# Splitting two of the seven first-layer pair contractions into three float32r passes with high and low halves of weights and products

A Trainium2 kernel in raw Bass, reviewed for correctness before it was run.

## The reference

~~~python
import numpy as np
import jax
import jax.numpy as jnp
def _softmax(x, axis=-1):
    return jax.nn.softmax(x, axis=axis)
def _gelu(x):
    return jax.nn.gelu(x, approximate=True)
def _silu(x):
    return jax.nn.silu(x)
def _sigmoid(x):
    return jax.nn.sigmoid(x)
def _layernorm(x, axis=-1, eps=1e-05):
    m = jnp.mean(x, axis=axis, keepdims=True)
    v = jnp.var(x, axis=axis, keepdims=True)
    return (x - m) / jnp.sqrt(v + eps)
def _scatter_add(tgt, idx, src, axis=0):
    return tgt.at[idx].add(src)
def _segment_sum(src, seg, n):
    return jax.ops.segment_sum(src, seg, n)
kernel_name = 'mk_dlrm_tower_d1_rec_r8_0f9653'
def setup_inputs(seed: int=0):
    np.random.seed(seed)
    _w = jnp.asarray
    def _rec_inputs():
        import jax
        import jax.numpy as jnp
        _tk = jax.random.key(seed)
        dense_ctx = jax.random.normal(jax.random.fold_in(_tk, 190), (2048, 16), jnp.float32)
        ids = jnp.stack([jax.random.randint(jax.random.fold_in(_tk, 200 + f), (2048,), 0, v, jnp.int32) for f, v in enumerate([125000, 12500, 1000, 12500, 12500, 125000, 125000, 1250, 1000, 125000, 1250, 12500, 12500, 125000, 1000, 12500, 1000, 125000, 1250, 12500, 1250, 12500, 1000, 1250, 1000, 12500, 125000, 1250, 1000, 12500, 125000, 125000, 1000, 1250, 1250, 12500, 1000, 12500, 125000])], axis=1)
        tbl_0 = 0.05 * jax.random.normal(jax.random.fold_in(_tk, 500 + 0), (125000, 16), jnp.float32)
        tbl_1 = 0.05 * jax.random.normal(jax.random.fold_in(_tk, 500 + 1), (12500, 16), jnp.float32)
        tbl_2 = 0.05 * jax.random.normal(jax.random.fold_in(_tk, 500 + 2), (1000, 16), jnp.float32)
        tbl_3 = 0.05 * jax.random.normal(jax.random.fold_in(_tk, 500 + 3), (12500, 16), jnp.float32)
        tbl_4 = 0.05 * jax.random.normal(jax.random.fold_in(_tk, 500 + 4), (12500, 16), jnp.float32)
        tbl_5 = 0.05 * jax.random.normal(jax.random.fold_in(_tk, 500 + 5), (125000, 16), jnp.float32)
        tbl_6 = 0.05 * jax.random.normal(jax.random.fold_in(_tk, 500 + 6), (125000, 16), jnp.float32)
        tbl_7 = 0.05 * jax.random.normal(jax.random.fold_in(_tk, 500 + 7), (1250, 16), jnp.float32)
        tbl_8 = 0.05 * jax.random.normal(jax.random.fold_in(_tk, 500 + 8), (1000, 16), jnp.float32)
        tbl_9 = 0.05 * jax.random.normal(jax.random.fold_in(_tk, 500 + 9), (125000, 16), jnp.float32)
        tbl_10 = 0.05 * jax.random.normal(jax.random.fold_in(_tk, 500 + 10), (1250, 16), jnp.float32)
        tbl_11 = 0.05 * jax.random.normal(jax.random.fold_in(_tk, 500 + 11), (12500, 16), jnp.float32)
        tbl_12 = 0.05 * jax.random.normal(jax.random.fold_in(_tk, 500 + 12), (12500, 16), jnp.float32)
        tbl_13 = 0.05 * jax.random.normal(jax.random.fold_in(_tk, 500 + 13), (125000, 16), jnp.float32)
        tbl_14 = 0.05 * jax.random.normal(jax.random.fold_in(_tk, 500 + 14), (1000, 16), jnp.float32)
        tbl_15 = 0.05 * jax.random.normal(jax.random.fold_in(_tk, 500 + 15), (12500, 16), jnp.float32)
        tbl_16 = 0.05 * jax.random.normal(jax.random.fold_in(_tk, 500 + 16), (1000, 16), jnp.float32)
        tbl_17 = 0.05 * jax.random.normal(jax.random.fold_in(_tk, 500 + 17), (125000, 16), jnp.float32)
        tbl_18 = 0.05 * jax.random.normal(jax.random.fold_in(_tk, 500 + 18), (1250, 16), jnp.float32)
        tbl_19 = 0.05 * jax.random.normal(jax.random.fold_in(_tk, 500 + 19), (12500, 16), jnp.float32)
        tbl_20 = 0.05 * jax.random.normal(jax.random.fold_in(_tk, 500 + 20), (1250, 16), jnp.float32)
        tbl_21 = 0.05 * jax.random.normal(jax.random.fold_in(_tk, 500 + 21), (12500, 16), jnp.float32)
        tbl_22 = 0.05 * jax.random.normal(jax.random.fold_in(_tk, 500 + 22), (1000, 16), jnp.float32)
        tbl_23 = 0.05 * jax.random.normal(jax.random.fold_in(_tk, 500 + 23), (1250, 16), jnp.float32)
        tbl_24 = 0.05 * jax.random.normal(jax.random.fold_in(_tk, 500 + 24), (1000, 16), jnp.float32)
        tbl_25 = 0.05 * jax.random.normal(jax.random.fold_in(_tk, 500 + 25), (12500, 16), jnp.float32)
        tbl_26 = 0.05 * jax.random.normal(jax.random.fold_in(_tk, 500 + 26), (125000, 16), jnp.float32)
        tbl_27 = 0.05 * jax.random.normal(jax.random.fold_in(_tk, 500 + 27), (1250, 16), jnp.float32)
        tbl_28 = 0.05 * jax.random.normal(jax.random.fold_in(_tk, 500 + 28), (1000, 16), jnp.float32)
        tbl_29 = 0.05 * jax.random.normal(jax.random.fold_in(_tk, 500 + 29), (12500, 16), jnp.float32)
        tbl_30 = 0.05 * jax.random.normal(jax.random.fold_in(_tk, 500 + 30), (125000, 16), jnp.float32)
        tbl_31 = 0.05 * jax.random.normal(jax.random.fold_in(_tk, 500 + 31), (125000, 16), jnp.float32)
        tbl_32 = 0.05 * jax.random.normal(jax.random.fold_in(_tk, 500 + 32), (1000, 16), jnp.float32)
        tbl_33 = 0.05 * jax.random.normal(jax.random.fold_in(_tk, 500 + 33), (1250, 16), jnp.float32)
        tbl_34 = 0.05 * jax.random.normal(jax.random.fold_in(_tk, 500 + 34), (1250, 16), jnp.float32)
        tbl_35 = 0.05 * jax.random.normal(jax.random.fold_in(_tk, 500 + 35), (12500, 16), jnp.float32)
        tbl_36 = 0.05 * jax.random.normal(jax.random.fold_in(_tk, 500 + 36), (1000, 16), jnp.float32)
        tbl_37 = 0.05 * jax.random.normal(jax.random.fold_in(_tk, 500 + 37), (12500, 16), jnp.float32)
        tbl_38 = 0.05 * jax.random.normal(jax.random.fold_in(_tk, 500 + 38), (125000, 16), jnp.float32)
        _rk = jax.random.fold_in(_tk, 7)
        W_top1 = 0.0606339 * jax.random.normal(jax.random.fold_in(_tk, 801), (272, 512), jnp.float32)
        W_top2 = 0.0441942 * jax.random.normal(jax.random.fold_in(_tk, 802), (512, 256), jnp.float32)
        W_top3 = 0.0625 * jax.random.normal(jax.random.fold_in(_tk, 803), (256, 1), jnp.float32)
        b_top1 = jnp.zeros((512,), jnp.float32)
        b_top2 = jnp.zeros((256,), jnp.float32)
        return (dense_ctx, ids, tbl_0, tbl_1, tbl_2, tbl_3, tbl_4, tbl_5, tbl_6, tbl_7, tbl_8, tbl_9, tbl_10, tbl_11, tbl_12, tbl_13, tbl_14, tbl_15, tbl_16, tbl_17, tbl_18, tbl_19, tbl_20, tbl_21, tbl_22, tbl_23, tbl_24, tbl_25, tbl_26, tbl_27, tbl_28, tbl_29, tbl_30, tbl_31, tbl_32, tbl_33, tbl_34, tbl_35, tbl_36, tbl_37, tbl_38, W_top1, b_top1, W_top2, b_top2, W_top3)
    dense_ctx, ids, tbl_0, tbl_1, tbl_2, tbl_3, tbl_4, tbl_5, tbl_6, tbl_7, tbl_8, tbl_9, tbl_10, tbl_11, tbl_12, tbl_13, tbl_14, tbl_15, tbl_16, tbl_17, tbl_18, tbl_19, tbl_20, tbl_21, tbl_22, tbl_23, tbl_24, tbl_25, tbl_26, tbl_27, tbl_28, tbl_29, tbl_30, tbl_31, tbl_32, tbl_33, tbl_34, tbl_35, tbl_36, tbl_37, tbl_38, W_top1, b_top1, W_top2, b_top2, W_top3 = _rec_inputs()
    def _L0_rec_setup():
        import jax, jax.numpy as jnp
        import numpy as np
        B, M, D = (1024, 39, 16)
        S1, S2 = (128, 128)
        def _cin_layer(x0, xk, W, b):
            out = jnp.einsum('bhd,bmd,shm->bsd', xk, x0, W) + b[None, :, None]
            return jax.nn.relu(out)
        key = jax.random.key(seed)
        k0, k1, k2 = jax.random.split(key, 3)
        x0 = jax.random.normal(k0, (B, M, D), dtype=jnp.float32)
        W1 = jax.random.normal(k1, (S1, M, M), dtype=jnp.float32) * 0.05
        b1 = jnp.zeros((S1,), dtype=jnp.float32)
        W2 = jax.random.normal(k2, (S2, S1, M), dtype=jnp.float32) * 0.05
        b2 = jnp.zeros((S2,), dtype=jnp.float32)
        return {'x0': x0, 'W1': W1, 'b1': b1, 'W2': W2, 'b2': b2}
    _L0_rec_all = _L0_rec_setup()
    _L0_rec_in = {k: v for k, v in _L0_rec_all.items() if k in ('W1', 'b1', 'W2', 'b2')}
    del _L0_rec_all
    return {'dense_ctx': dense_ctx, 'ids': ids, 'tbl_0': tbl_0, 'tbl_1': tbl_1, 'tbl_2': tbl_2, 'tbl_3': tbl_3, 'tbl_4': tbl_4, 'tbl_5': tbl_5, 'tbl_6': tbl_6, 'tbl_7': tbl_7, 'tbl_8': tbl_8, 'tbl_9': tbl_9, 'tbl_10': tbl_10, 'tbl_11': tbl_11, 'tbl_12': tbl_12, 'tbl_13': tbl_13, 'tbl_14': tbl_14, 'tbl_15': tbl_15, 'tbl_16': tbl_16, 'tbl_17': tbl_17, 'tbl_18': tbl_18, 'tbl_19': tbl_19, 'tbl_20': tbl_20, 'tbl_21': tbl_21, 'tbl_22': tbl_22, 'tbl_23': tbl_23, 'tbl_24': tbl_24, 'tbl_25': tbl_25, 'tbl_26': tbl_26, 'tbl_27': tbl_27, 'tbl_28': tbl_28, 'tbl_29': tbl_29, 'tbl_30': tbl_30, 'tbl_31': tbl_31, 'tbl_32': tbl_32, 'tbl_33': tbl_33, 'tbl_34': tbl_34, 'tbl_35': tbl_35, 'tbl_36': tbl_36, 'tbl_37': tbl_37, 'tbl_38': tbl_38, 'W_top1': W_top1, 'b_top1': b_top1, 'W_top2': W_top2, 'b_top2': b_top2, 'W_top3': W_top3, 'L0_rec_W1': _L0_rec_in['W1'], 'L0_rec_b1': _L0_rec_in['b1'], 'L0_rec_W2': _L0_rec_in['W2'], 'L0_rec_b2': _L0_rec_in['b2']}
def reference(dense_ctx, ids, tbl_0, tbl_1, tbl_2, tbl_3, tbl_4, tbl_5, tbl_6, tbl_7, tbl_8, tbl_9, tbl_10, tbl_11, tbl_12, tbl_13, tbl_14, tbl_15, tbl_16, tbl_17, tbl_18, tbl_19, tbl_20, tbl_21, tbl_22, tbl_23, tbl_24, tbl_25, tbl_26, tbl_27, tbl_28, tbl_29, tbl_30, tbl_31, tbl_32, tbl_33, tbl_34, tbl_35, tbl_36, tbl_37, tbl_38, W_top1, b_top1, W_top2, b_top2, W_top3, L0_rec_W1, L0_rec_b1, L0_rec_W2, L0_rec_b2):
    import jax
    import jax.numpy as jnp
    def _L0_rec_ref(x0, W1, b1, W2, b2):
        import jax, jax.numpy as jnp
        import numpy as np
        B, M, D = (1024, 39, 16)
        S1, S2 = (128, 128)
        def _cin_layer(x0, xk, W, b):
            out = jnp.einsum('bhd,bmd,shm->bsd', xk, x0, W) + b[None, :, None]
            return jax.nn.relu(out)
        x1 = _cin_layer(x0, x0, W1, b1)
        x2 = _cin_layer(x0, x1, W2, b2)
        p1 = x1.sum(axis=-1)
        p2 = x2.sum(axis=-1)
        return jnp.concatenate([p1, p2], axis=-1)
    e = jnp.stack([tbl_0[ids[:, 0]], tbl_1[ids[:, 1]], tbl_2[ids[:, 2]], tbl_3[ids[:, 3]], tbl_4[ids[:, 4]], tbl_5[ids[:, 5]], tbl_6[ids[:, 6]], tbl_7[ids[:, 7]], tbl_8[ids[:, 8]], tbl_9[ids[:, 9]], tbl_10[ids[:, 10]], tbl_11[ids[:, 11]], tbl_12[ids[:, 12]], tbl_13[ids[:, 13]], tbl_14[ids[:, 14]], tbl_15[ids[:, 15]], tbl_16[ids[:, 16]], tbl_17[ids[:, 17]], tbl_18[ids[:, 18]], tbl_19[ids[:, 19]], tbl_20[ids[:, 20]], tbl_21[ids[:, 21]], tbl_22[ids[:, 22]], tbl_23[ids[:, 23]], tbl_24[ids[:, 24]], tbl_25[ids[:, 25]], tbl_26[ids[:, 26]], tbl_27[ids[:, 27]], tbl_28[ids[:, 28]], tbl_29[ids[:, 29]], tbl_30[ids[:, 30]], tbl_31[ids[:, 31]], tbl_32[ids[:, 32]], tbl_33[ids[:, 33]], tbl_34[ids[:, 34]], tbl_35[ids[:, 35]], tbl_36[ids[:, 36]], tbl_37[ids[:, 37]], tbl_38[ids[:, 38]]], axis=1)
    z = _L0_rec_ref(e, L0_rec_W1, L0_rec_b1, L0_rec_W2, L0_rec_b2)
    z = z.reshape(z.shape[0], -1)
    h = jnp.concatenate([z, dense_ctx], axis=1)
    h = jnp.maximum(h @ W_top1 + b_top1, 0.0)
    h = jnp.maximum(h @ W_top2 + b_top2, 0.0)
    y = h @ W_top3
    return y
_drawn_inputs = setup_inputs
def setup_inputs(seed=0):
    import zlib
    import numpy as np
    out = dict(_drawn_inputs(seed))
    spreads = {'b_top1': (0.0, 0.1),
     'b_top2': (0.0, 0.1),
     'L0_rec_b1': (0.0, 0.1),
     'L0_rec_b2': (0.0, 0.1)}
    factors = {'tbl_0': 4.692,
     'tbl_1': 4.412,
     'tbl_2': 7.655,
     'tbl_3': 6.196,
     'tbl_4': 6.465,
     'tbl_5': 7.359,
     'tbl_6': 5.559,
     'tbl_7': 4.538,
     'tbl_8': 8.0,
     'tbl_9': 7.156,
     'tbl_10': 6.356,
     'tbl_11': 5.758,
     'tbl_12': 5.396,
     'tbl_14': 8.0,
     'tbl_15': 6.365,
     'tbl_16': 7.344,
     'tbl_17': 4.612,
     'tbl_18': 5.422,
     'tbl_19': 4.478,
     'tbl_20': 8.0,
     'tbl_21': 3.338,
     'tbl_22': 8.0,
     'tbl_23': 7.276,
     'tbl_24': 7.732,
     'tbl_25': 4.987,
     'tbl_26': 4.492,
     'tbl_27': 6.732,
     'tbl_28': 7.922,
     'tbl_29': 5.234,
     'tbl_30': 5.102,
     'tbl_31': 3.06,
     'tbl_32': 7.974,
     'tbl_33': 7.562,
     'tbl_34': 7.195,
     'tbl_35': 7.044,
     'tbl_36': 8.0,
     'tbl_37': 8.0,
     'tbl_38': 6.19,
     'tbl_13': 4.033}
    for name, (base, spread) in spreads.items():
        noise = np.random.default_rng([zlib.crc32(name.encode()), seed]).standard_normal(out[name].shape)
        drawn = base * np.exp(spread * noise) if base else spread * noise
        out[name] = jnp.asarray(drawn.astype(out[name].dtype))
    for name, factor in factors.items():
        out[name] = (out[name] * factor).astype(out[name].dtype)
    return out
~~~

## The kernel before

This version passed the check below.

~~~python
from contextlib import ExitStack
import concourse.bass as bass
from concourse import mybir
F32 = mybir.dt.float32
F32R = mybir.dt.float32r
I32 = mybir.dt.int32
ALU = mybir.AluOpType
ACT = mybir.ActivationFunctionType
AX = mybir.AxisListType
P = 128
M = 39
D = 16
S = 128
PER = P // M
KR = PER * M
SHIFT = [(0, 0, 0), (1, 4, 6), (3, 15, 14), (10, 20, 27), (0, 17)]
EDGES = [(0, 1), (0, 2), (1, 2), (0, 3), (1, 3), (2, 3), (0, 4)]
KT = len(EDGES)
USES = len(SHIFT)
KEPT = USES - 1
ROWS = [M * len(SHIFT[g]) for _, g in EDGES]
LOW = 64
XR = LOW + M
COUNTED = sorted(min((b - a) % M, (a - b) % M) for f, g in EDGES for a, b in zip(SHIFT[f], SHIFT[g]))
assert COUNTED == list(range((M + 1) // 2)), "every pair of fields once"
QUAD = 4
BANK = 4
NB = -(-M // BANK)
RING = 5
SLOTS = QUAD * NB
ACT_BANKS = (0, 3, 5, 7)
BLOCKS = [min(BANK, M - BANK * n) for n in range(NB)]
ACT_BLOCKS = [BLOCKS[n] if n in ACT_BANKS else 0 for n in range(NB)]
DVE_BLOCKS = [0 if n in ACT_BANKS else BLOCKS[n] for n in range(NB)]
NA = sum(ACT_BLOCKS)
NF = sum(DVE_BLOCKS)
ACT_UPTO = [sum(ACT_BLOCKS[:n + 1]) for n in range(NB)]
DVE_UPTO = [sum(DVE_BLOCKS[:n + 1]) for n in range(NB)]
LEAVES = NA + 1
ADDS = 5
SETS = 4
LAG = 2
PAIR = 2 * D
QUADS = PAIR // QUAD
PAIRB = PAIR * NB
EARLY = 8
SELECT = [1, 5, 12, 24]
MULTIPLY = [3 + 4 * t for t in range(KT)]
CONTRACT = [8 + 4 * t for t in range(KT)]
TURN, PLAIN, LOW0 = 28, 30, 31
RELU_X1, SPLIT_X1 = 33, 35
SUM_X1, SUM_X2 = 9, 17
TURN_Z2, COPY_Z2, LAYER1, RELU_H1 = 32, 32, 38, 38
LAYER2, RELU_H2, LAYER3, COPY_Y = 1, 1, 4, 4
ARRANGE = 10
GATHERS = [(M - 15) * d // EARLY for d in range(EARLY + 1)] + [M - 15 + 15 * (d - EARLY) // (D - EARLY) for d in range(EARLY + 1, D + 1)]
def cin_kernel(nc, tables, ids, dense_t, sel, w1a, w1b, b1, w2, b2, wt1, bt1, wt2, bt2, wt3, out):
    B = ids.shape[0]
    NBLK = B // P
    ITERS = NBLK // 2
    DN = dense_t.shape[0]
    N1 = wt1.shape[1] // P
    N2 = wt2.shape[1] // P
    with ExitStack() as ctx:
        def sb(name, shape, dt=F32):
            return ctx.enter_context(nc.sbuf_tensor(name, shape, dt))
        def sem(name):
            return ctx.enter_context(nc.semaphore(name))
        w2h = sb("w2h", [P, M * S], F32R)
        w2l = sb("w2l", [P, M * S], F32R)
        leaves = sb("leaves", [P, SETS, LEAVES, S])
        leaves_flat = leaves[:].rearrange("p a b c -> p (a b c)")
        w2f = leaves_flat[:, 0:M * S]
        w1c = sb("w1c", [P, KT, S])
        w1t = sb("w1t", [P, KT, S])
        ident = sb("ident", [P, P])
        b1c = sb("b1c", [P, 1])
        b2r = sb("b2r", [P, S])
        idx = sb("idx", [P, 2, M], I32)
        emb = sb("emb", [P, 2, M * D])
        x0 = sb("x0", [P, 2, D, KR])
        xs = sb("xs", [XR, QUAD * P], F32R)
        sels = sb("sels", [XR, KEPT * KR], F32R)
        self_ = sb("self", [XR, KEPT * KR])
        fac = sb("fac", [P, KEPT, QUAD * P])
        pair = sb("pair", [P, KT, QUAD * P])
        x1f = sb("x1f", [P, 2, QUAD * P])
        x1h = sb("x1h", [P, 2, QUAD * P], F32R)
        x1l = sb("x1l", [P, 2, QUAD * P], F32R)
        z1q = sb("z1q", [P, 2, QUAD, P])
        x2r = sb("x2r", [P, 2, QUAD, S])
        z2q = sb("z2q", [P, 2, QUAD, S])
        wt1s = sb("wt1s", [P, 3, N1 * P])
        wt2s = sb("wt2s", [P, N1, N2 * P])
        wt3s = sb("wt3s", [P, N2])
        bt1s = sb("bt1s", [P, N1])
        bt2s = sb("bt2s", [P, N2])
        dts = sb("dts", [DN, 2, P])
        z2t = sb("z2t", [S, P])
        h1 = sb("h1", [P, N1, P])
        h2 = sb("h2", [P, N2, P])
        yrow = sb("yrow", [1, 2, P])
        ps = ctx.enter_context(nc.psum_tensor("ps", [P, 8, 512], F32))
        TR, X1 = RING, RING + 2
        w1_in = sem("w1_in")
        b_in = sem("b_in")
        mlp_in = sem("mlp_in")
        w2_in = sem("w2_in")
        set_up = sem("set_up")
        w1_zero = sem("w1_zero")
        xs_zero = sem("xs_zero")
        w1_sum = sem("w1_sum")
        w2_high = sem("w2_high")
        w2_low = sem("w2_low")
        idx_in = [sem("idx_in0"), sem("idx_in1")]
        gathered = [sem("gathered0"), sem("gathered1")]
        x0_set = sem("x0_set")
        sel_in = sem("sel_in")
        sel_set = sem("sel_set")
        dense_in = [sem("dense_in0"), sem("dense_in1")]
        hi0_set = sem("hi0_set")
        lo0_set = sem("lo0_set")
        turned = sem("turned")
        fac_set = sem("fac_set")
        pair_set = sem("pair_set")
        x1_sum = sem("x1_sum")
        x1_set = sem("x1_set")
        high_set = sem("high_set")
        low_set = sem("low_set")
        z1q_set = sem("z1q_set")
        z1_set = sem("z1_set")
        bank_full = sem("bank_full")
        fma = sem("fma")
        scaled = sem("scaled")
        tree = sem("tree")
        x2_set = sem("x2_set")
        z2q_set = sem("z2q_set")
        z2_half = sem("z2_half")
        z2_set = sem("z2_set")
        m_turn = sem("m_turn")
        m_z2t = sem("m_z2t")
        m_h1 = sem("m_h1")
        m_r1 = sem("m_r1")
        m_h2 = sem("m_h2")
        m_r2 = sem("m_r2")
        m_y = sem("m_y")
        m_yc = sem("m_yc")
        y_out = [sem("y_out0"), sem("y_out1")]
        z1_half = sem("z1_half")
        MLP_LOADS = 6
        block = ctx.enter_context(nc.Block())
        def wait(eng, s, it, per, k):
            v = it * per + k
            if isinstance(v, int) and v <= 0:
                return
            eng.wait_ge(s, v)
        def iterations(eng, body):
            body(0, True, False)
            with eng.Fori(1, ITERS - 1) as it:
                body(it, False, False)
            body(ITERS - 1, False, True)
        out_rows = out.rearrange("(k b) a -> k (b a)", b=P)
        @block.sync
        def _(sp):
            for u in range(2):
                sp.dma_start(idx[:, u, :], ids[u * P:(u + 1) * P, :]).then_inc(idx_in[u], 16)
            sp.dma_start(self_[:, :], sel).then_inc(sel_in, 16)
            for u in range(2):
                sp.dma_start(dts[:, u, :], dense_t[:, u * P:(u + 1) * P]).then_inc(dense_in[u], 16)
            sp.dma_start(w1c[0:KR, :, :], w1a).then_inc(w1_in, 16)
            sp.wait_ge(w1_zero, 1)
            sp.dma_start(w1t[M:ROWS[-1], KT - 1, :], w1b[M:ROWS[-1], KT - 1, :]).then_inc(w1_in, 16)
            sp.dma_start(w1t[0:KR, 0:KT - 1, :], w1b[:, 0:KT - 1, :]).then_inc(w1_in, 16)
            sp.dma_start(b1c[:, :], b1.rearrange("(p a) -> p a", a=1)).then_inc(b_in, 16)
            sp.dma_start(w2f, w2).then_inc(w2_in, 16)
            sp.dma_start(b2r[:, :], b2.rearrange("(a s) -> a s", a=1).broadcast_to([P, S])).then_inc(b_in, 16)
            sp.dma_start(wt1s[:, 0:2, :], wt1[0:2 * P, :].rearrange("(k p) n -> p k n", p=P)).then_inc(mlp_in, 16)
            sp.dma_start(wt1s[0:DN, 2, :], wt1[2 * P:2 * P + DN, :]).then_inc(mlp_in, 16)
            sp.dma_start(wt2s[:, :, :], wt2.rearrange("(k p) n -> p k n", p=P)).then_inc(mlp_in, 16)
            sp.dma_start(wt3s[:, :], wt3).then_inc(mlp_in, 16)
            sp.dma_start(bt1s[:, :], bt1).then_inc(mlp_in, 16)
            sp.dma_start(bt2s[:, :], bt2).then_inc(mlp_in, 16)
            def body(it, first, last):
                for u in range(2):
                    if not first or u == 1:
                        blk = u - 1
                        v = blk % 2
                        wait(sp, m_yc, it, 2, blk + 1)
                        sp.dma_start(out_rows[bass.ds(it * 2 + blk, 1), :], yrow[0:1, v, :]).then_inc(y_out[v], 16)
                        if not (last and u == 1):
                            sp.dma_start(dts[:, v, :], dense_t[:, bass.ds((it * 2 + blk + 2) * P, P)]).then_inc(dense_in[v], 16)
                    if not last:
                        wait(sp, gathered[u], it, 16 * M, 16 * M)
                        sp.dma_start(idx[:, u, :], ids[bass.ds((it * 2 + u + 2) * P, P), :]).then_inc(idx_in[u], 16)
            iterations(sp, body)
            sp.wait_ge(m_yc, NBLK)
            sp.dma_start(out_rows[NBLK - 1:NBLK, :], yrow[0:1, 1, :]).then_inc(y_out[1], 16)
            for u in range(2):
                sp.wait_ge(y_out[u], 16 * ITERS)
        @block.gpsimd
        def _(pool):
            pool.memset(ident[:, :], 0.0).then_inc(set_up, 1)
            pool.wait_ge(set_up, 1)
            pool.affine_select(out=ident[:, :], in_=ident[:, :], compare_op=ALU.not_equal, fill=1.0, base=0,
                               pattern=[[-1, P]], channel_multiplier=1).then_inc(set_up, 1)
            def gather(u, f0, f1):
                for f in range(f0, f1):
                    pool.indirect_dma_start(
                        out=emb[:, u, f * D:(f + 1) * D], out_offset=None, in_=tables[f],
                        in_offset=bass.IndirectOffsetOnAxis(ap=idx[:, u, f:f + 1], axis=0)).then_inc(gathered[u], 16)
            def add_quads(it, blk, quads, quads_set, half, whole):
                u = blk % 2
                wait(pool, quads_set, it, QUADS, (blk + 1) * 4)
                pool.tensor_tensor(quads[:, u, 0:2, :], quads[:, u, 0:2, :], quads[:, u, 2:4, :], ALU.add).then_inc(half, 1)
                wait(pool, half, it, 2, blk + 1)
                pool.tensor_tensor(quads[:, u, 0, :], quads[:, u, 0, :], quads[:, u, 1, :], ALU.add).then_inc(whole, 1)
            def body(it, first, last):
                for t in range(PAIR):
                    u, d = divmod(t, D)
                    ahead = 1 if d < EARLY else 2
                    blk = u + ahead
                    v = blk % 2
                    if not (last and blk > 1):
                        if d == EARLY:
                            wait(pool, idx_in[v], it, 16, 16 * (blk // 2 + 1))
                            wait(pool, x0_set, it, 2 * PER, (blk - 1) * PER)
                    if d == D - 2:
                        add_quads(it, u, z1q, z1q_set, z1_half, z1_set)
                    if d == 3 and not (first and u == 0):
                        add_quads(it, u - 1, z2q, z2q_set, z2_half, z2_set)
                    r = t % SETS
                    wait(pool, scaled, it, PAIR * NA, (t + 1) * NA)
                    wait(pool, fma, it, PAIR * NF, (t + 1) * NF)
                    steps = [(leaves[:, r, 0:8, :], leaves[:, r, 8:16, :]),
                             (leaves[:, r, 0:4, :], leaves[:, r, 4:8, :]),
                             (leaves[:, r, 0:2, :], leaves[:, r, 2:4, :]),
                             (leaves[:, r, 0, :], leaves[:, r, 1, :]),
                             (leaves[:, r, 0, :], leaves[:, r, 16, :])]
                    for k, (a, b) in enumerate(steps):
                        if k:
                            wait(pool, tree, it, PAIR * ADDS, t * ADDS + k)
                        pool.tensor_tensor(a, a, b, ALU.add).then_inc(tree, 1)
                    if not (last and blk > 1):
                        done = M - 15 if ahead == 2 else -15
                        gather(v, GATHERS[d] - done, GATHERS[d + 1] - done)
            pool.wait_ge(idx_in[0], 16)
            gather(0, 0, M)
            pool.wait_ge(idx_in[1], 16)
            gather(1, 0, 15)
            iterations(pool, body)
            add_quads(ITERS - 1, 1, z2q, z2q_set, z2_half, z2_set)
        @block.scalar
        def _(act):
            def arrange(it, u, blk, j):
                wait(act, gathered[u], it, 16 * M, 16 * M * (blk // 2 + 1))
                wait(act, fma, it, PAIR * NF, (blk - 1) * D * NF)
                act.copy(x0[:, u, :, j * M:(j + 1) * M], emb[:, u, :].rearrange("p (f d) -> p d f", d=D)).then_inc(x0_set, 1)
            def plain_x0(it, q):
                wait(act, turned, it, QUADS * USES, q * USES + 1)
                act.copy(xs[0:M, :], ps[0:M, TR + q % 2, :]).then_inc(hi0_set, 1)
                wait(act, pair_set, it, QUADS * KT, q * KT)
                act.copy(fac[0:KR, 0, :], ps[0:KR, TR + q % 2, :]).then_inc(fac_set, 1)
            def keep_factor(it, q, g):
                wait(act, turned, it, QUADS * USES, q * USES + g + 1)
                act.copy(fac[0:KR, g, :], ps[0:KR, TR + (q + g) % 2, :]).then_inc(fac_set, 1)
            def relu_x1(it, q):
                wait(act, x1_sum, it, QUADS, q + 1)
                wait(act, z1q_set, it, QUADS, q - 1)
                act.activation(x1f[:, q % 2, :], ps[:, X1, :], ACT.Relu, bias=b1c[:, :]).then_inc(x1_set, 1)
                wait(act, x1_set, it, QUADS, q + 1)
                wait(act, bank_full, it, PAIRB, (q - 1) * SLOTS)
                act.copy(x1h[:, q % 2, :], x1f[:, q % 2, :]).then_inc(high_set, 1)
            def relu_x2(it, t):
                quad = t // QUAD
                wait(act, tree, it, PAIR * ADDS, (t + 1) * ADDS)
                wait(act, z2q_set, it, QUADS, quad - 1)
                act.activation(x2r[:, quad % 2, t % QUAD, :], leaves[:, t % SETS, 0, :], ACT.Relu).then_inc(x2_set, 1)
            def relu_h1(it, blk):
                wait(act, m_h1, it, 2, blk + 1)
                for m in range(N1):
                    act.activation(h1[:, m, :], ps[:, X1, m * P:(m + 1) * P], ACT.Relu, bias=bt1s[:, m:m + 1]).then_inc(m_r1, 1)
            def relu_h2(it, blk):
                wait(act, m_h2, it, 2, blk + 1)
                for m in range(N2):
                    act.activation(h2[:, m, :], ps[:, X1, m * P:(m + 1) * P], ACT.Relu, bias=bt2s[:, m:m + 1]).then_inc(m_r2, 1)
            def copy_y(it, blk):
                wait(act, m_y, it, 2, blk + 1)
                wait(act, y_out[blk % 2], it, 16, 16 * (blk // 2))
                act.copy(yrow[0:1, blk % 2, :], ps[0:1, X1, 0:P]).then_inc(m_yc, 1)
            def body(it, first, last):
                for t in range(PAIR):
                    u, d = divmod(t, D)
                    r = t % SETS
                    wait(act, x2_set, it, PAIR, t - SETS + 1)
                    for n in range(NB):
                        if ACT_BLOCKS[n]:
                            wait(act, bank_full, it, PAIRB, t * NB + n + 1)
                        for k in range(ACT_BLOCKS[n]):
                            a = (ACT_UPTO[n - 1] if n else 0) + k
                            m = n * BANK + k
                            slot = LEAVES - 1 if a == 0 else a - 1
                            act.activation(leaves[:, r, slot, :], ps[:, n % RING, k * S:(k + 1) * S], ACT.Copy,
                                           scale=x0[:, u, d, m:m + 1]).then_inc(scaled, 1)
                        s = (t % QUAD) * NB + n
                        q = t // QUAD + 1
                        if n == 5 and not (first and t < LAG):
                            relu_x2(it, t - LAG)
                        if d == ARRANGE and n in (0, 2, 4) and not (last and u == 1):
                            arrange(it, (u + 1) % 2, u + 1, n // 2)
                        if s == PLAIN and not (last and q + 1 >= QUADS):
                            plain_x0(it, q + 1)
                        if not (first and u == 0):
                            if (q % 4, s) == (2, RELU_H1):
                                relu_h1(it, u - 1)
                            if (q % 4, s) == (3, RELU_H2):
                                relu_h2(it, u - 1)
                            if (q % 4, s) == (3, COPY_Y):
                                copy_y(it, u - 1)
                        if last and q == QUADS:
                            continue
                        if s in SELECT[:KEPT - 1]:
                            keep_factor(it, q, SELECT.index(s) + 1)
                        if s == RELU_X1:
                            relu_x1(it, q)
            act.wait_ge(sel_in, 16)
            act.copy(sels[:, :], self_[:, :]).then_inc(sel_set, 1)
            act.wait_ge(w2_in, 16)
            act.copy(w2h[:, :], w2f).then_inc(w2_high, 1)
            act.wait_ge(b_in, 32)
            act.wait_ge(xs_zero, 1)
            for j in range(PER):
                arrange(0, 0, 0, j)
            plain_x0(0, 0)
            for g in range(1, KEPT):
                keep_factor(0, 0, g)
            relu_x1(0, 0)
            plain_x0(0, 1)
            act.wait_ge(w2_low, 1)
            act.wait_ge(mlp_in, 16 * MLP_LOADS)
            iterations(act, body)
            for t in range(PAIR - LAG, PAIR):
                relu_x2(ITERS - 1, t)
            relu_h1(ITERS - 1, 1)
            relu_h2(ITERS - 1, 1)
            copy_y(ITERS - 1, 1)
        @block.vector
        def _(dve):
            def multiply(it, q, t):
                rows, (f, g) = ROWS[t], EDGES[t]
                if g < KEPT:
                    wait(dve, fac_set, it, QUADS * KEPT, q * KEPT + g + 1)
                else:
                    wait(dve, turned, it, QUADS * USES, q * USES + g + 1)
                if t == 0:
                    wait(dve, x1_sum, it, QUADS, q)
                dve.tensor_tensor(pair[0:rows, t, :], ps[0:rows, TR + (q + g) % 2, :], fac[0:rows, f, :],
                                  ALU.mult).then_inc(pair_set, 1)
            def low_x0(it, q):
                wait(dve, hi0_set, it, QUADS, q + 1)
                wait(dve, fac_set, it, QUADS * KEPT, q * KEPT + 1)
                dve.tensor_tensor(xs[LOW:XR, :], ps[0:M, TR + q % 2, :], xs[0:M, :].bitcast(F32),
                                  ALU.subtract).then_inc(lo0_set, 1)
            def split_x1(it, q):
                blk, quad = divmod(q, 4)
                wait(dve, high_set, it, QUADS, q + 1)
                wait(dve, bank_full, it, PAIRB, (q - 1) * SLOTS)
                dve.tensor_tensor(x1l[:, q % 2, :], x1f[:, q % 2, :], x1h[:, q % 2, :].bitcast(F32),
                                  ALU.subtract).then_inc(low_set, 1)
            def sum_x1(it, q):
                blk, quad = divmod(q, 4)
                if quad == 0:
                    wait(dve, m_h1, it, 2, blk - 1)
                dve.tensor_reduce(z1q[:, blk % 2, quad, :], x1f[:, q % 2, :].rearrange("p (d b) -> p b d", d=QUAD),
                                  AX.X, ALU.add).then_inc(z1q_set, 1)
            def sum_x2(it, quad):
                blk = quad // 4
                wait(dve, x2_set, it, PAIR, (quad + 1) * QUAD)
                if quad % 4 == 0:
                    wait(dve, m_turn, it, 2, blk - 1)
                dve.tensor_reduce(z2q[:, blk % 2, quad % 4, :], x2r[:, quad % 2, :, :].rearrange("p d s -> p s d"),
                                  AX.X, ALU.add).then_inc(z2q_set, 1)
            def body(it, first, last):
                for t in range(PAIR):
                    u, d = divmod(t, D)
                    r = t % SETS
                    for n in range(NB):
                        if DVE_BLOCKS[n]:
                            wait(dve, bank_full, it, PAIRB, t * NB + n + 1)
                        for k in range(DVE_BLOCKS[n]):
                            f = (DVE_UPTO[n - 1] if n else 0) + k
                            m = n * BANK + k
                            own = leaves[:, r, LEAVES - 2 + f % 2, :]
                            start = own
                            if f == 0:
                                start = b2r[:, :]
                                wait(dve, tree, it, PAIR * ADDS, (t - SETS + 1) * ADDS)
                            elif f == 1:
                                wait(dve, scaled, it, PAIR * NA, t * NA + 1)
                            else:
                                wait(dve, fma, it, PAIR * NF, t * NF + f - 1)
                            dve.scalar_tensor_tensor(out=own, in0=ps[:, n % RING, k * S:(k + 1) * S],
                                                     scalar=x0[:, u, d, m:m + 1], in1=start,
                                                     op0=ALU.mult, op1=ALU.add).then_inc(fma, 1)
                        s = (t % QUAD) * NB + n
                        q = t // QUAD + 1
                        if s == SUM_X1:
                            sum_x1(it, q - 1)
                        if s == SUM_X2 and not (first and q == 1):
                            sum_x2(it, q - 2)
                        if s == LOW0 and not (last and q + 1 >= QUADS):
                            low_x0(it, q + 1)
                        if (q % 4, s) == (2, COPY_Z2) and not (first and u == 0):
                            copy_z2t(it, u - 1)
                        if last and q == QUADS:
                            continue
                        if s in MULTIPLY:
                            multiply(it, q, MULTIPLY.index(s))
                        if s == SPLIT_X1:
                            split_x1(it, q)
            def copy_z2t(it, blk):
                wait(dve, m_turn, it, 2, blk + 1)
                dve.tensor_copy(z2t[:, :], ps[:, TR, 0:P]).then_inc(m_z2t, 1)
            dve.memset(w1t[0:KR, KT - 1, :], 0.0).then_inc(w1_zero, 1)
            dve.memset(xs[:, :].bitcast(F32), 0.0).then_inc(xs_zero, 1)
            dve.wait_ge(w1_in, 48)
            dve.tensor_tensor(w1c[0:KR, :, :], w1c[0:KR, :, :], w1t[0:KR, :, :], ALU.add).then_inc(w1_sum, 1)
            dve.wait_ge(w2_high, 1)
            dve.tensor_tensor(w2l[:, :], w2f, w2h[:, :].bitcast(F32), ALU.subtract).then_inc(w2_low, 1)
            dve.wait_ge(b_in, 32)
            low_x0(0, 0)
            for t in range(KT):
                multiply(0, 0, t)
            split_x1(0, 0)
            low_x0(0, 1)
            iterations(dve, body)
            sum_x2(ITERS - 1, QUADS - 1)
            copy_z2t(ITERS - 1, 1)
        @block.tensor
        def _(pe):
            def turn(it, q):
                blk, quad = divmod(q, 4)
                wait(pe, x0_set, it, 2 * PER, (blk + 1) * PER)
                wait(pe, pair_set, it, QUADS * KT, q * KT - 1)
                for i in range(QUAD):
                    mm = pe.transpose(ps[0:KR, TR + q % 2, i * P:(i + 1) * P], x0[:, blk % 2, quad * QUAD + i, :],
                                      ident[:, :])
                mm.then_inc(turned, 1)
            def select(it, q, g):
                rows = M * len(SHIFT[g])
                if g == 1:
                    wait(pe, lo0_set, it, QUADS, q + 1)
                    wait(pe, pair_set, it, QUADS * KT, q * KT)
                    if q % 4 == 3:
                        wait(pe, m_z2t, it, 2, q // 4)
                elif g > 2:
                    wait(pe, pair_set, it, QUADS * KT, q * KT + 1 + max(t for t in range(KT) if EDGES[t][1] == g - 2))
                pe.matmul(ps[0:rows, TR + (q + g) % 2, :], sels[:, (g - 1) * KR:(g - 1) * KR + rows], xs[:, :], start=True,
                          stop=True).then_inc(turned, 1)
            def contract(it, q, t):
                rows = ROWS[t]
                wait(pe, pair_set, it, QUADS * KT, q * KT + t + 1)
                if t == 0:
                    wait(pe, x1_set, it, QUADS, q)
                    if q % 4 == 3:
                        wait(pe, m_yc, it, 2, q // 4)
                mm = pe.matmul(ps[:, X1, :], w1c[0:rows, t, :], pair[0:rows, t, :], start=(t == 0), stop=(t == KT - 1))
                if t == KT - 1:
                    mm.then_inc(x1_sum, 1)
            def turn_z2(it, blk):
                wait(pe, z2_set, it, 2, blk + 1)
                wait(pe, pair_set, it, QUADS * KT, min(blk * 4 + 7, QUADS) * KT)
                pe.transpose(ps[:, TR, 0:P], z2q[:, blk % 2, 0, :], ident[:, :]).then_inc(m_turn, 1)
            def layer1(it, blk):
                u = blk % 2
                wait(pe, m_z2t, it, 2, blk + 1)
                wait(pe, z1_set, it, 2, blk + 1)
                wait(pe, x1_set, it, QUADS, min(blk * 4 + 7, QUADS))
                wait(pe, dense_in[u], it, 16, 16 * (blk // 2 + 1))
                zin = [(wt1s[:, 0, :], z1q[:, u, 0, :]), (wt1s[:, 1, :], z2t[:, :]), (wt1s[0:DN, 2, :], dts[:, u, :])]
                for m in range(N1):
                    for k, (w, x) in enumerate(zin):
                        mm = pe.matmul(ps[:, X1, m * P:(m + 1) * P], w[:, m * P:(m + 1) * P], x, start=(k == 0), stop=(k == 2))
                mm.then_inc(m_h1, 1)
            def layer2(it, blk):
                wait(pe, m_r1, it, 2 * N1, (blk + 1) * N1)
                for m in range(N2):
                    for k in range(N1):
                        mm = pe.matmul(ps[:, X1, m * P:(m + 1) * P], wt2s[:, k, m * P:(m + 1) * P], h1[:, k, :],
                                       start=(k == 0), stop=(k == N1 - 1))
                mm.then_inc(m_h2, 1)
            def layer3(it, blk):
                wait(pe, m_r2, it, 2 * N2, (blk + 1) * N2)
                for k in range(N2):
                    mm = pe.matmul(ps[0:1, X1, 0:P], wt3s[:, k:k + 1], h2[:, k, :], start=(k == 0), stop=(k == N2 - 1))
                mm.then_inc(m_y, 1)
            def body(it, first, last):
                for t in range(PAIR):
                    u = t // D
                    for n in range(NB):
                        s = (t % QUAD) * NB + n
                        q = t // QUAD + 1
                        if s == TURN and not (last and q + 1 >= QUADS):
                            turn(it, q + 1)
                        if not (first and u == 0):
                            if (q % 4, s) == (2, TURN_Z2):
                                turn_z2(it, u - 1)
                            if (q % 4, s) == (2, LAYER1):
                                layer1(it, u - 1)
                            if (q % 4, s) == (3, LAYER2):
                                layer2(it, u - 1)
                            if (q % 4, s) == (3, LAYER3):
                                layer3(it, u - 1)
                        if not (last and q == QUADS):
                            if s in SELECT:
                                select(it, q, SELECT.index(s) + 1)
                            if s in CONTRACT:
                                contract(it, q, CONTRACT.index(s))
                        if s == 0:
                            wait(pe, low_set, it, QUADS, q)
                            wait(pe, high_set, it, QUADS, q)
                        g = t * NB + n - RING
                        tt, nn = divmod(g, NB)
                        if nn in ACT_BANKS:
                            wait(pe, scaled, it, PAIR * NA, tt * NA + ACT_UPTO[nn])
                        else:
                            wait(pe, fma, it, PAIR * NF, tt * NF + DVE_UPTO[nn])
                        par, at = (t // QUAD) % 2, (t % QUAD) * P
                        hi, lo = x1h[:, par, at:at + P], x1l[:, par, at:at + P]
                        w = slice(n * BANK * S, (n * BANK + BLOCKS[n]) * S)
                        dst = ps[:, n % RING, 0:BLOCKS[n] * S]
                        pe.matmul(dst, hi, w2h[:, w], start=True, stop=False)
                        pe.matmul(dst, hi, w2l[:, w], start=False, stop=False)
                        pe.matmul(dst, lo, w2h[:, w], start=False, stop=True).then_inc(bank_full, 1)
            pe.wait_ge(set_up, 2)
            pe.wait_ge(w1_sum, 1)
            pe.wait_ge(sel_set, 1)
            turn(0, 0)
            select(0, 0, 1)
            select(0, 0, 2)
            for t in range(KT):
                contract(0, 0, t)
                if t == 0 or t == 2:
                    select(0, 0, 3 + t // 2)
            turn(0, 1)
            pe.wait_ge(w2_low, 1)
            pe.wait_ge(mlp_in, 16 * MLP_LOADS)
            iterations(pe, body)
            turn_z2(ITERS - 1, 1)
            layer1(ITERS - 1, 1)
            layer2(ITERS - 1, 1)
            layer3(ITERS - 1, 1)
def kernel(**inputs):
    import numpy as np
    import concourse.bacc as bacc
    from concourse.bass_utils import run_bass_kernel_spmd
    a = {k: np.asarray(v) for k, v in inputs.items()}
    field = np.array([[(i + k) % M for k in (*SHIFT[g], 0)[:PER] for i in range(M)] for g in range(USES)])
    i, j = (field[[e[n] for e in EDGES]].T for n in range(2))
    row = np.arange(XR)[:, None, None] % LOW
    sel = (row == field[None, 1:]) * np.ones(1, np.float32)
    w1 = a["L0_rec_W1"].transpose(1, 2, 0)
    arrays = {f"tbl_{f}": a[f"tbl_{f}"] for f in range(M)}
    arrays |= {
        "ids": a["ids"], "dense_t": a["dense_ctx"].T, "sel": sel.reshape(XR, -1),
        "w1a": w1[i, j], "w1b": w1[j, i], "b1": a["L0_rec_b1"],
        "w2": a["L0_rec_W2"].transpose(1, 2, 0).reshape(S, M * S), "b2": a["L0_rec_b2"],
        "wt1": a["W_top1"], "bt1": a["b_top1"].reshape(-1, P).T, "wt2": a["W_top2"],
        "bt2": a["b_top2"].reshape(-1, P).T, "wt3": a["W_top3"].reshape(-1, P).T,
    }
    arrays = {n: np.ascontiguousarray(x) for n, x in arrays.items()}
    nc = bacc.Bacc("TRN2", target_bir_lowering=False, num_devices=1)
    ap = {n: nc.dram_tensor(n, x.shape, mybir.dt.from_np(x.dtype), kind="ExternalInput").ap() for n, x in arrays.items()}
    out = nc.dram_tensor("y", (a["ids"].shape[0], 1), F32, kind="ExternalOutput").ap()
    tables = [ap[f"tbl_{f}"] for f in range(M)]
    cin_kernel(nc, tables, *(ap[n] for n in ("ids", "dense_t", "sel", "w1a", "w1b", "b1", "w2", "b2", "wt1", "bt1", "wt2",
                                             "bt2", "wt3")), out)
    r = run_bass_kernel_spmd(nc, [arrays], core_ids=[0])
    return r.results[0]["y"]
~~~

## The change

Two of the seven pair contractions of the first interaction layer (edges 1 and 4) stop using a full fp32 matmul. They become three float32r matmuls over high and low halves, as the second layer already does. ScalarE rounds `pair` into `pair_h`, VectorE forms the remainder `pair_l`, and the weights are split once at start-up into `w1h` and `w1l`. `CONTRACT` moves two slots later for these edges so that the extra halving steps fit between multiply and contraction.

~~~diff
--- before.py
+++ after.py
@@ -18,8 +18,9 @@
 KT = len(EDGES)
 USES = len(SHIFT)
 KEPT = USES - 1
 ROWS = [M * len(SHIFT[g]) for _, g in EDGES]
+HALVED = (1, 4)
 LOW = 64
 XR = LOW + M
 COUNTED = sorted(min((b - a) % M, (a - b) % M) for f, g in EDGES for a, b in zip(SHIFT[f], SHIFT[g]))
 assert COUNTED == list(range((M + 1) // 2)), "every pair of fields once"
@@ -44,10 +45,12 @@
 QUADS = PAIR // QUAD
 PAIRB = PAIR * NB
 EARLY = 8
 SELECT = [1, 5, 12, 24]
+HALVE_HIGH = [MULTIPLY_AT + 1 for MULTIPLY_AT in (7, 19)]
+HALVE_LOW = [MULTIPLY_AT + 2 for MULTIPLY_AT in (7, 19)]
 MULTIPLY = [3 + 4 * t for t in range(KT)]
-CONTRACT = [8 + 4 * t for t in range(KT)]
+CONTRACT = [8 + 4 * t + 2 * (t in HALVED) for t in range(KT)]
 TURN, PLAIN, LOW0 = 28, 30, 31
 RELU_X1, SPLIT_X1 = 33, 35
 SUM_X1, SUM_X2 = 9, 17
 TURN_Z2, COPY_Z2, LAYER1, RELU_H1 = 32, 32, 38, 38
@@ -83,8 +86,12 @@
         sels = sb("sels", [XR, KEPT * KR], F32R)
         self_ = sb("self", [XR, KEPT * KR])
         fac = sb("fac", [P, KEPT, QUAD * P])
         pair = sb("pair", [P, KT, QUAD * P])
+        pair_h = sb("pair_h", [P, len(HALVED), QUAD * P], F32R)
+        pair_l = sb("pair_l", [P, len(HALVED), QUAD * P], F32R)
+        w1h = sb("w1h", [P, len(HALVED), S], F32R)
+        w1l = sb("w1l", [P, len(HALVED), S], F32R)
         x1f = sb("x1f", [P, 2, QUAD * P])
         x1h = sb("x1h", [P, 2, QUAD * P], F32R)
         x1l = sb("x1l", [P, 2, QUAD * P], F32R)
         z1q = sb("z1q", [P, 2, QUAD, P])
@@ -122,8 +129,12 @@
         lo0_set = sem("lo0_set")
         turned = sem("turned")
         fac_set = sem("fac_set")
         pair_set = sem("pair_set")
+        pair_high = sem("pair_high")
+        pair_low = sem("pair_low")
+        w1_high = sem("w1_high")
+        w1_low = sem("w1_low")
         x1_sum = sem("x1_sum")
         x1_set = sem("x1_set")
         high_set = sem("high_set")
         low_set = sem("low_set")
@@ -262,8 +273,13 @@
                 act.copy(fac[0:KR, 0, :], ps[0:KR, TR + q % 2, :]).then_inc(fac_set, 1)
             def keep_factor(it, q, g):
                 wait(act, turned, it, QUADS * USES, q * USES + g + 1)
                 act.copy(fac[0:KR, g, :], ps[0:KR, TR + (q + g) % 2, :]).then_inc(fac_set, 1)
+            def high_pair(it, q, n):
+                rows = ROWS[HALVED[n]]
+                wait(act, pair_set, it, QUADS * KT, q * KT + HALVED[n] + 1)
+                wait(act, x1_sum, it, QUADS, q)
+                act.copy(pair_h[0:rows, n, :], pair[0:rows, HALVED[n], :]).then_inc(pair_high, 1)
             def relu_x1(it, q):
                 wait(act, x1_sum, it, QUADS, q + 1)
                 wait(act, z1q_set, it, QUADS, q - 1)
                 act.activation(x1f[:, q % 2, :], ps[:, X1, :], ACT.Relu, bias=b1c[:, :]).then_inc(x1_set, 1)
@@ -319,8 +335,10 @@
                         if last and q == QUADS:
                             continue
                         if s in SELECT[:KEPT - 1]:
                             keep_factor(it, q, SELECT.index(s) + 1)
+                        if s in HALVE_HIGH:
+                            high_pair(it, q, HALVE_HIGH.index(s))
                         if s == RELU_X1:
                             relu_x1(it, q)
             act.wait_ge(sel_in, 16)
             act.copy(sels[:, :], self_[:, :]).then_inc(sel_set, 1)
@@ -330,10 +348,15 @@
             act.wait_ge(xs_zero, 1)
             for j in range(PER):
                 arrange(0, 0, 0, j)
             plain_x0(0, 0)
+            act.wait_ge(w1_sum, 1)
+            for n, t in enumerate(HALVED):
+                act.copy(w1h[0:KR, n, :], w1c[0:KR, t, :]).then_inc(w1_high, 1)
             for g in range(1, KEPT):
                 keep_factor(0, 0, g)
+            for n in range(len(HALVED)):
+                high_pair(0, 0, n)
             relu_x1(0, 0)
             plain_x0(0, 1)
             act.wait_ge(w2_low, 1)
             act.wait_ge(mlp_in, 16 * MLP_LOADS)
@@ -354,8 +377,13 @@
                 if t == 0:
                     wait(dve, x1_sum, it, QUADS, q)
                 dve.tensor_tensor(pair[0:rows, t, :], ps[0:rows, TR + (q + g) % 2, :], fac[0:rows, f, :],
                                   ALU.mult).then_inc(pair_set, 1)
+            def low_pair(it, q, n):
+                rows = ROWS[HALVED[n]]
+                wait(dve, pair_high, it, QUADS * len(HALVED), q * len(HALVED) + n + 1)
+                dve.tensor_tensor(pair_l[0:rows, n, :], pair[0:rows, HALVED[n], :], pair_h[0:rows, n, :].bitcast(F32),
+                                  ALU.subtract).then_inc(pair_low, 1)
             def low_x0(it, q):
                 wait(dve, hi0_set, it, QUADS, q + 1)
                 wait(dve, fac_set, it, QUADS * KEPT, q * KEPT + 1)
                 dve.tensor_tensor(xs[LOW:XR, :], ps[0:M, TR + q % 2, :], xs[0:M, :].bitcast(F32),
@@ -414,8 +442,10 @@
                         if last and q == QUADS:
                             continue
                         if s in MULTIPLY:
                             multiply(it, q, MULTIPLY.index(s))
+                        if s in HALVE_LOW:
+                            low_pair(it, q, HALVE_LOW.index(s))
                         if s == SPLIT_X1:
                             split_x1(it, q)
             def copy_z2t(it, blk):
                 wait(dve, m_turn, it, 2, blk + 1)
@@ -429,8 +459,15 @@
             dve.wait_ge(b_in, 32)
             low_x0(0, 0)
             for t in range(KT):
                 multiply(0, 0, t)
+                if t in HALVED:
+                    low_pair(0, 0, HALVED.index(t))
+                if t == 0:
+                    dve.wait_ge(w1_high, len(HALVED))
+                    for n, h in enumerate(HALVED):
+                        dve.tensor_tensor(w1l[0:KR, n, :], w1c[0:KR, h, :], w1h[0:KR, n, :].bitcast(F32),
+                                          ALU.subtract).then_inc(w1_low, 1)
             split_x1(0, 0)
             low_x0(0, 1)
             iterations(dve, body)
             sum_x2(ITERS - 1, QUADS - 1)
@@ -462,9 +499,17 @@
                 if t == 0:
                     wait(pe, x1_set, it, QUADS, q)
                     if q % 4 == 3:
                         wait(pe, m_yc, it, 2, q // 4)
-                mm = pe.matmul(ps[:, X1, :], w1c[0:rows, t, :], pair[0:rows, t, :], start=(t == 0), stop=(t == KT - 1))
+                if t in HALVED:
+                    n = HALVED.index(t)
+                    wait(pe, pair_low, it, QUADS * len(HALVED), q * len(HALVED) + n + 1)
+                    passes = [(w1h, pair_h), (w1l, pair_h), (w1h, pair_l)]
+                    passes = [(w[0:rows, n, :], x[0:rows, n, :]) for w, x in passes]
+                else:
+                    passes = [(w1c[0:rows, t, :], pair[0:rows, t, :])]
+                for n, (w, x) in enumerate(passes):
+                    mm = pe.matmul(ps[:, X1, :], w, x, start=(t == 0 and n == 0), stop=(t == KT - 1 and n == len(passes) - 1))
                 if t == KT - 1:
                     mm.then_inc(x1_sum, 1)
             def turn_z2(it, blk):
                 wait(pe, z2_set, it, 2, blk + 1)
@@ -533,8 +578,9 @@
                         pe.matmul(dst, lo, w2h[:, w], start=False, stop=True).then_inc(bank_full, 1)
             pe.wait_ge(set_up, 2)
             pe.wait_ge(w1_sum, 1)
             pe.wait_ge(sel_set, 1)
+            pe.wait_ge(w1_low, len(HALVED))
             turn(0, 0)
             select(0, 0, 1)
             select(0, 0, 2)
             for t in range(KT):
~~~

## The check

The check is the build for the chip, then a run in the instruction-level simulator with its race detector on. The run must end, and the outputs must be finite and agree with the reference within bounds. The ways it can end:

A. it passes
B. a data race: two accesses to the same memory (SBUF, PSUM or DRAM) that nothing orders, a PSUM bank conflict among them
C. a semaphore race: a wait that different increments can meet, or an increment or clear that is not ordered with a wait and can change what the wait sees
D. deadlock or hang: instructions wait on each other for ever, whether the build finds the cycle, the simulator stops, or the run times out
E. NaN or inf turns up in an output or on the way
F. wrong values: finite, but they differ from the reference by more than the check allows
G. a read of memory that was never written or still holds another tile's data, or an access out of bounds
H. the build refuses the kernel: no space, an operand or instruction that the hardware rules do not allow, or a check of the builder such as low-precision accumulation
I. the chip stops the program with an error

## The review, before the run

**Start-up order.** This is the riskiest area, because the change adds waits to three engines' prologues. The prologues must be traced together.

- TensorE waits on `set_up`, `w1_sum` and `sel_set`, then on the new `pe.wait_ge(w1_low, len(HALVED))`, which needs 2. Only after that does it run `turn(0, 0)`, the first instruction that raises `turned`.
- VectorE raises `w1_low` only inside `for t in range(KT)`, under `if t == 0:`. That is after `low_x0(0, 0)` and `multiply(0, 0, 0)`.
- `low_x0(0, 0)` waits `hi0_set` at 0 + 0 + 1 = 1. The helper skips a wait only when `v <= 0`, so this one is real.
- `multiply(0, 0, 0)` also needs `fac_set` at 2.
- ScalarE raises `hi0_set` in `plain_x0(0, 0)`, which first waits `turned` at 1.
- Its `w1h` copies, which raise `w1_high`, come after `plain_x0(0, 0)` in the same stream.

This closes a cycle. TensorE waits for `w1_low`, VectorE waits for `hi0_set`, and ScalarE waits for `turned`, which only TensorE can raise. `w1_low` has no other producer, and `turned` comes only from `turn` and `select`, both behind the wait. `w1_low` stays at 0.

GpSimd finishes its initial gathers and stops on `scaled`. SP stops on a later semaphore. Nothing can break the cycle.

Before the change the order worked, because `w1_sum` and `sel_set` were raised before any dependence on `turned`. The first contraction that needs `w1l` is `contract(0, 0, 1)`. The wait would have been satisfiable there, or just before the contraction loop.

**Rest of the prologue, supposing the wait stood later.**
- ScalarE runs `keep_factor` 1 to 3, then `high_pair` 0 and 1. `keep_factor(0, 0, 3)` needs `turned` at 4, from `select(0, 0, 3)` after contraction 0. That needs only `pair_set` 1.
- VectorE's `low_pair` 0 then gets `pair_high` 1. No second cycle appears.

**Steady-state counts.**
- `pair_high` and `pair_low` gain 2 per quad and 16 per iteration. This matches `QUADS * len(HALVED)`, and quad 0 comes from the prologue.
- Slots run multiply 7 and 19, high 8 and 20, low 9 and 21, contract 14 and 26. Each consumer lies after its producer.
- The last quad is skipped on all engines by the same condition.

**Buffer reuse.**
- `pair_h` is rewritten only after `wait(act, x1_sum, it, QUADS, q)`, so the previous quad's contraction has finished.
- `pair_l` follows through `pair_high`.
- `pair` is rewritten after `x1_sum`, which implies that both halving reads finished.

**PSUM accumulation.** `start` is set only for t = 0 on its first pass, and `stop` only for t = 6. Edges 1 and 4 accumulate in the middle of the group in bank `X1`. `CONTRACT` becomes 8, 14, 16, 20, 26, 28, 32, so order is kept.

**Shapes and initialisation.** Edges 1 and 4 both have 117 rows. `w1h` and `w1l` are written over `0:KR`, and no other rows are read.

**Space.** The new tensors add 10 KiB per partition. The total is about 182,000 bytes, below the roughly 208 KiB that the Trainium skill's SBUF page gives as usable. Four more semaphores are harmless.

**Numerics.** High-high, low-high and high-low passes drop only the low-low term, as the second layer does.

**Least trust:** `pe.wait_ge(w1_low, len(HALVED))` ahead of `turn(0, 0)`. The stall comes before any of the new data paths runs, so a race or a wrong value there cannot show first.

Chances: A 1%, B 1%, C 0.5%, D 95%, E 0.3%, F 0.5%, G 0.4%, H 1%, I 0.3%.

Forecast: D

## The result

The version deadlocked.

~~~text
DeadlockException: Deadlock detected!
simulate(): machine quiescent with 17 timeline(s) still parked — deadlock:
  core 0 I-13601: parked on SemWait { wait: SyncWait { sync_type: semaphore, id: 127, ant_name: Some("w1_low"), wait_mode: sem_ge_imm, wait_value: Some(2), wait_reg: None }, receive_overhead_ns: 12 }
  core 0 I-2400: parked on SemWait { wait: SyncWait { sync_type: semaphore, id: 121, ant_name: Some("turned"), wait_mode: sem_ge_imm, wait_value: Some(1), wait_reg: None }, receive_overhead_ns: 8 }
  core 0 I-2401: parked on DeviceAcquire { device: Engine { engine: Activation, component: WAIT_STAGE }, role: OTHER, parts: DeviceParts { mask: 65535, mode: 0 } }
  core 0 I-2403: parked on DeviceAcquire { device: Engine { engine: Activation, component: WAIT_STAGE }, role: OTHER, parts: DeviceParts { mask: 65535, mode: 0 } }
  core 0 I-2404: parked on DeviceAcquire { device: Engine { engine: Activation, component: WAIT_STAGE }, role: OTHER, parts: DeviceParts { mask: 65535, mode: 0 } }
  core 0 I-2406: parked on DeviceAcquire { device: Engine { engine: Activation, component: WAIT_STAGE }, role: OTHER, parts: DeviceParts { mask: 65535, mode: 0 } }
  core 0 I-2408: parked on DeviceAcquire { device: Engine { engine: Activation, component: WAIT_STAGE }, role: OTHER, parts: DeviceParts { mask: 65535, mode: 0 } }
  core 0 I-2410: parked on DeviceAcquire { device: Engine { engine: Activation, component: WAIT_STAGE }, role: OTHER, parts: DeviceParts { mask: 65535, mode: 0 } }
  core 0 I-2412: parked on DeviceAcquire { device: Engine { engine: Activation, component: WAIT_STAGE }, role: OTHER, parts: DeviceParts { mask: 65535, mode: 0 } }
  core 0 I-2414: parked on DeviceAcquire { device: Engine { engine: Activation, component: WAIT_STAGE }, role: OTHER, parts: DeviceParts { mask: 65535, mode: 0 } }
  core 0 I-2422: parked on DeviceAcquire { device: Engine { engine: Activation, component: ISSUE_QUEUE }, role: OTHER, parts: DeviceParts { mask: 65535, mode: 0 } }
  core 0 I-315: parked on SemWait { wait: SyncWait { sync_type: semaphore, id: 136, ant_name: Some("scaled"), wait_mode: sem_ge_imm, wait_value: Some(16), wait_reg: None }, receive_overhead_ns: 8 }
  core 0 I-5899: parked on SemWait { wait: SyncWait { sync_type: semaphore, id: 119, ant_name: Some("hi0_set"), wait_mode: sem_ge_imm, wait_value: Some(1), wait_reg: None }, receive_overhead_ns: 11 }
  core 0 I-73: parked on SemWait { wait: SyncWait { sync_type: semaphore, id: 149, ant_name: Some("m_yc"), wait_mode: sem_
~~~

## The repair

A later version passed the same check. Against the failing version:

~~~diff
--- before.py
+++ after.py
@@ -344,18 +344,18 @@
             act.copy(sels[:, :], self_[:, :]).then_inc(sel_set, 1)
             act.wait_ge(w2_in, 16)
             act.copy(w2h[:, :], w2f).then_inc(w2_high, 1)
+            act.wait_ge(w1_sum, 1)
+            for n, t in enumerate(HALVED):
+                act.copy(w1h[0:KR, n, :], w1c[0:KR, t, :]).then_inc(w1_high, 1)
             act.wait_ge(b_in, 32)
             act.wait_ge(xs_zero, 1)
             for j in range(PER):
                 arrange(0, 0, 0, j)
             plain_x0(0, 0)
-            act.wait_ge(w1_sum, 1)
-            for n, t in enumerate(HALVED):
-                act.copy(w1h[0:KR, n, :], w1c[0:KR, t, :]).then_inc(w1_high, 1)
             for g in range(1, KEPT):
                 keep_factor(0, 0, g)
-            for n in range(len(HALVED)):
-                high_pair(0, 0, n)
+                if g >= KEPT - len(HALVED):
+                    high_pair(0, 0, g - KEPT + len(HALVED))
             relu_x1(0, 0)
             plain_x0(0, 1)
             act.wait_ge(w2_low, 1)
@@ -456,17 +456,16 @@
             dve.tensor_tensor(w1c[0:KR, :, :], w1c[0:KR, :, :], w1t[0:KR, :, :], ALU.add).then_inc(w1_sum, 1)
             dve.wait_ge(w2_high, 1)
             dve.tensor_tensor(w2l[:, :], w2f, w2h[:, :].bitcast(F32), ALU.subtract).then_inc(w2_low, 1)
+            dve.wait_ge(w1_high, len(HALVED))
+            for n, h in enumerate(HALVED):
+                dve.tensor_tensor(w1l[0:KR, n, :], w1c[0:KR, h, :], w1h[0:KR, n, :].bitcast(F32),
+                                  ALU.subtract).then_inc(w1_low, 1)
             dve.wait_ge(b_in, 32)
             low_x0(0, 0)
             for t in range(KT):
                 multiply(0, 0, t)
                 if t in HALVED:
                     low_pair(0, 0, HALVED.index(t))
-                if t == 0:
-                    dve.wait_ge(w1_high, len(HALVED))
-                    for n, h in enumerate(HALVED):
-                        dve.tensor_tensor(w1l[0:KR, n, :], w1c[0:KR, h, :], w1h[0:KR, n, :].bitcast(F32),
-                                          ALU.subtract).then_inc(w1_low, 1)
             split_x1(0, 0)
             low_x0(0, 1)
             iterations(dve, body)
~~~

## Which parts matter

Each of these was run through the same check:

- the repair without its part at lines 352 to 358 (from `act.wait_ge(w1_sum, 1)`) of the failing version: passed the check
- the repair without its part at lines 465 to 469 (from `if t == 0:`) of the failing version: passed the check
- only the part of the repair at lines 347 to 347 (from `act.wait_ge(b_in, 32)`) of the failing version: deadlocked, as before
- only the part of the repair at lines 352 to 358 (from `act.wait_ge(w1_sum, 1)`) of the failing version: deadlocked, as before
- only the part of the repair at lines 459 to 459 (from `dve.wait_ge(b_in, 32)`) of the failing version: deadlocked, as before
- only the part of the repair at lines 465 to 469 (from `if t == 0:`) of the failing version: deadlocked, as before

## Why

The fault is the place of one new wait relative to its only producer. The lines involved, in each engine's code order:

- **TensorE prologue.** It has waits on `set_up`, `w1_sum` and `sel_set`, then the new `pe.wait_ge(w1_low, len(HALVED))`, which asks for 2. `turn(0, 0)` follows, then the first two selects. Only `turn` and `select` increment `turned`, and every one of them is behind this wait.
- **ScalarE prologue.** `plain_x0(0, 0)` starts with a wait for `turned` at 0 + 0 + 1 = 1. It then raises `hi0_set`. The copies into `w1h` that raise `w1_high` come after it.
- **VectorE prologue.** `low_x0(0, 0)` waits for `hi0_set` at 1. Then comes `multiply(0, 0, 0)`. The subtractions that raise `w1_low` follow, under `if t == 0:` and behind `dve.wait_ge(w1_high, len(HALVED))`.

TensorE therefore waits for VectorE, VectorE for ScalarE, and ScalarE for TensorE. `w1_low` stays at 0.

The tool reports the same three edges: waits on `w1_low` for 2, `turned` for 1 and `hi0_set` for 1. The code has one possible waiter for each: TensorE, ScalarE's `plain_x0(0, 0)` and VectorE's `low_x0(0, 0)`. The Activation entries at `WAIT_STAGE` and `ISSUE_QUEUE` are instructions held up on that engine. The wait on `scaled` for 16 fits GpSimd's first trip, where `(t + 1) * NA` is 16. The wait on `m_yc` fits SP waiting for the first output. Both are consequences, not causes.

There are two paths from `w1_low` back to `turned`. One runs through VectorE's own order: the `w1l` subtractions stand after `low_x0(0, 0)`. The other runs through `w1_high`: the `w1h` copies stand after `plain_x0(0, 0)`. Cutting one leaves the other, and the runs show this:

- With only the insertion at 347 (`w1h` copied early), it deadlocked as before.
- With only the insertion at 459 (`w1l` formed early), it deadlocked as before.

The two insertions together are the cure. ScalarE now copies `w1h` after `w2h`, needing only `w1_sum` beyond the loads awaited before it. VectorE raises `w1_sum` before it waits for `w2_high`. VectorE then forms `w1l` before `low_x0(0, 0)`. No step up to `w1_low` depends on `turned`, so TensorE's wait is met and the start-up proceeds. This removes the cycle itself. The wait on `w1_low` is kept, so nothing is merely silenced.

The other two parts are not needed singly:

- The repair without 352 to 358 passed. There `w1h` is written twice, and `high_pair` still comes after all the `keep_factor` calls. The interleaving of `high_pair` therefore has nothing to do with the deadlock.
- The repair without 465 to 469 passed. There `w1l` is written twice.

Either removal alone leaves the deadlock. Removing 352 to 358 takes away the only producer of `w1_high`, and removing 465 to 469 the only producer of `w1_low`. In the full repair they delete duplicates.

The evidence leaves some things open. The two insertions with neither removal were not run together. A smaller change by the code is to move `pe.wait_ge(w1_low, len(HALVED))` to just before the TensorE loop of contractions, or to `contract(0, 0, 1)`; this was not run. Whether that wait could be dropped, with `pair_low` doing its work, was also not run.

## On a chip

The chip would hang too: the cycle is in the kernel's own semaphores, and the Trainium skill's page on debugging hangs lists an unsatisfiable set of waits as a cause of hangs. Its PSUM page says that ScalarE and VectorE queues are strict FIFO and that TensorE's matmuls start in program order, so by the code no later instruction could get past the blocked ones and free them. No run on a chip is shown.

## The review in hindsight

The review was right. The deciding step was to trace the three prologues together and ask of each new wait where its increment stands in its producer's stream: "`w1_low` has no other producer, and `turned` comes only from `turn` and `select`, both behind the wait." It computed the wait values, and noted that the helper skips a wait only for `v <= 0`, so `hi0_set` at 1 is real. The tool names those three waits with the same values, and the waits on `scaled` and `m_yc` fit what it said of GpSimd and SP.

It also listed that the `w1h` copies follow `plain_x0(0, 0)`, which is the second path. Its sentence stating the cycle named only the path through `hi0_set`. The part runs show that both paths must be cut if the TensorE wait stays where it is.

Its claim that no second cycle appears when all `keep_factor` calls precede the `high_pair` calls is borne out by the repair without lines 352 to 358, which passed in that order. Its suggestion to place the wait later was not run.

## What to carry to other kernels

When a change adds a wait to an engine's start-up, find the instruction whose increment meets that wait and list everything that stands before it in its own stream. If anything there depends, even through a third engine, on work that the waiting engine does after the new wait, the kernel cannot start. There may be several such paths: here adding the early step on ScalarE alone, or on VectorE alone, still deadlocked. Where an engine waits for prepared constants before it starts the pipeline, check that their preparation stands ahead of the first step that depends on the pipeline, on every engine that takes part in it.
